# A change to a kernel

A Trainium2 kernel in raw Bass. Each change is traced through the code before it is run; then its result is given, and at the end why.

## The inputs

From the reference program:

~~~python
kernel_name = 'mk_xattn_seq_d2_seqx_r4_21ef65'
~~~

The reference program's inputs, by name, type and shape:

~~~text
x: float32 [4, 512, 320]
ctx_2048: float32 [4, 1024, 512]
fside_S_0: float32 [512]
L0_xattn_W_q: float32 [320, 320]
L0_xattn_W_k: float32 [512, 320]
L0_xattn_W_v: float32 [512, 320]
L0_xattn_W_k_ip: float32 [512, 320]
L0_xattn_W_v_ip: float32 [512, 320]
L0_xattn_W_out: float32 [320, 320]
L0_xattn_b_out: float32 [320]
L1_xattn_Wq: float32 [320, 320]
L1_xattn_Wk: float32 [320, 512]
L1_xattn_Wv: float32 [320, 512]
L1_xattn_Wk_ip: float32 [320, 512]
L1_xattn_Wv_ip: float32 [320, 512]
L1_xattn_Wo: float32 [320, 320]
L1_xattn_bo: float32 [320]
~~~

## The kernel

This version passes the check below. Parts that the changes do not touch are left out, as marked.

~~~python
import math
from collections import Counter, deque
from contextlib import ExitStack
import concourse.bass as bass
from concourse import mybir
ALU = mybir.AluOpType
ACT = mybir.ActivationFunctionType
F32 = mybir.dt.float32
F32R = mybir.dt.float32r
BF16 = mybir.dt.bfloat16
AX_X = mybir.AxisListType.X
P = 128
HEADS = 20
GROUP = 2
# ... lines 15 to 26 left out
VCOLS = 2 * VH
SEG = 256
# ... lines 29 to 38 left out
BATCHES, PARTS = 4, 2
B, SQ, D, E, T = BATCHES * PARTS, 512 // PARTS, 320, 512, 1024
DH = D // HEADS
SCALE = float(DH) ** -0.5
NM = -(-D // P)
NE = E // P
NT = T // P
ST = SQ // P
HS = HEADS * ST
NG = HEADS // GROUP
MW = [min(P, D - P * m) for m in range(NM)]
UNITS = [(layer, b) for layer in range(2) for b in range(B)]
UNIT_KEYS = 2
NU = NT // UNIT_KEYS
# ... lines 53 to 58 stand in the diff
    def add(layer, i):
        k, r = divmod(i, PER_GROUP)
        x = (layer * B + k // NG, k % NG)
        if x not in number:
            number[x] = len(groups)
            groups.append(x)
        units.append((number[x], x[0], x[1] * GROUP + r // NU, r % NU))
# ... lines 66 to 71 left out
class Pause:
    def __init__(self, count):
        self.count = count
class Order:
    def __init__(self):
        self.steps, self.count, self.nth = [], Counter(), {}
        self.job, self.bank, self.bank_turn, self.before = {}, {}, {}, {}
        self.banks = deque(["spare", "score1", "av0", "acc0", "acc1", "acc2", "acc3"])
        self.latest_job = dict.fromkeys(self.banks, -1)
        self.note = {}
    def add(self, *step):
        self.steps.append(step)
        self.nth[step] = self.count[step[0]]
        self.count[step[0]] += 1
    def open_job(self, *key):
        self.banks.rotate(-1)
        bank = self.banks[0]
        self.job[key] = len(self.job)
        self.bank[key] = bank
        self.before[key] = self.latest_job[bank]
        self.latest_job[bank] = self.job[key]
        return self.job[key]
def plan():
# ... lines 95 to 99 left out
    for n, (g, _, _, _) in enumerate(chunks):
# ... lines 101 to 106 left out
    windows = [upper[i] for i in range(0, len(upper), WINDOW)] + list(range(tail, len(chunks), WINDOW))
    window_at = {n: w for w, n in enumerate(windows)}
    def window_of(n):
        return max(w for w, at in enumerate(windows) if at <= n)
    def phase(n):
# ... lines 112 to 118 stand in the diff
            pieces.append((slot_no[0] + 2, step))
    def drain():
        while pieces:
            o.add(*pieces.popleft()[1])
# ... lines 123 to 125 left out
    def split(u, m, key):
        settle()
        i = done["splits"]
        done["splits"] += 1
        o.add("split", u, m, key, i)
        def first():
            o.add("split_hi", u, m, key, i)
        later.append((now[0] + 1, first))
        def lower():
            o.add("lower", u, m, key, i)
            done["part"][i % 2] += 1
# ... lines 137 to 148 stand in the diff
        def x_split():
            o.note["x_split", u] = done["x_in"]
            o.add("x_split", u)
            put_off(*[("x_split_lo", u, i) for i in range(2)])
        def q_task(m):
            def go():
                drain()
                job = o.open_job("q", u, m)
                for k in range(NM):
                    o.add("q", u, m, k)
                    if k < NM - 1:
                        yield
                done["x_in"] = job
                split(u, m, ("q", u, m))
# ... lines 163 to 171 stand in the diff
            o.note["kv_loads", u] = max(done["w"], done["ctx"])
            o.add("kv_loads", u)
            if u == B:
                o.add("edge_loads", u)
        tasks = [loads, Pause(3)]
# ... lines 177 to 258 left out
    def close(u):
        layer, b = UNITS[u]
        def fuse():
            drain()
# ... lines 263 to 272 left out
            pass
        fusing = [fuse, idle] + [fuse_exp(i) for i in range(4)] + [idle] + [fuse_probs(i) for i in range(3)]
# ... lines 275 to 288 stand in the diff
            def go():
                o.open_job("turn", u, m)
                steps = ST + 1 if layer == 0 else 1
                for k in range(steps):
                    o.add("turn", u, m, k)
                    if k < steps - 1:
# ... lines 295 to 298 left out
        tasks += [lambda m=m: residual(m) for m in range(NM)]
        tasks += [(ST + 1 if layer == 0 else 1, turn(m)) for m in range(NM)]
# ... lines 301 to 316 stand in the diff
                current.clear()
            return
# ... lines 319 to 342 left out
        layer = UNITS[u][0]
# ... lines 344 to 352 left out
    def turn_head(u, h):
        if h == 0:
# ... lines 355 to 361 stand in the diff
    wq_loads()
    x_loads()
    wq_split()
    x_split()
# ... lines 366 to 380 left out
    while rest or top:
        drain()
# ... lines 383 to 389 left out
    drain()
    o.add("tokens", 0, c)
    settle()
    drain()
    jobs, under_way = [], {}
    def add_job(tasks, deadline, side="q"):
        jobs.append([deadline, deque(tasks), side, 0])
    blocks_seen = []
    def last_block(m):
        if ("finish", LAST - 1, NM - 1, NM - 1) not in o.nth:
            urgent.append((now[0] + 4, lambda: last_block(m)))
            return
        put_off(*[("combine_block", LAST, m, i) for i in range(4)])
        blocks_seen.append(m)
        if blocks_seen != list(range(m + 1)):
# ... lines 405 to 418 stand in the diff
    def last_close():
        o.open_job("turn", LAST, NM - 1)
        for m in range(NM):
            o.open_job("finish", LAST, m)
        for m in range(NM):
            for k in range(NM - 1):
                o.add("finish", LAST, m, k)
        drain()
# ... lines 427 to 429 left out
    def unit_done(u):
        layer, b = UNITS[u]
# ... lines 432 to 443 left out
        else:
            first, second = close(u)
# ... lines 446 to 451 left out
    def job_tasks(g):
        weight = [{"lead": 16, "woven": 20, "tail": 4}[phase(n)] for n in windows]
        total, rate = 0, 0
        for d, tasks, _, ready in sorted(jobs, key=lambda x: x[0]):
# ... lines 456 to 459 left out
        while True:
            first = {}
# ... lines 462 to 477 left out
    bank_ended = {}
    for m in range(1, NM):
# ... lines 480 to 485 stand in the diff
    agenda, top_agenda, latest_at = {}, {}, {}
    for g in range(1, groups):
# ... lines 488 to 495 left out
        tasks = maxima(g)
# ... lines 497 to 515 left out
        _, u, h, c = chunks[n]
# ... lines 517 to 530 left out
        for _ in range(limit):
# ... lines 532 to 561 left out
    second = top_agenda.pop(0)
# ... lines 563 to 567 left out
        layer, b = UNITS[u]
# ... lines 569 to 650 left out
def cross_attention_pair(nc, a, out):
    o, seq, chunks, tail = plan()
    nth, job, bank_of, before, note = o.nth, o.job, o.bank, o.before, o.note
# ... lines 654 to 681 left out
    ctx = ExitStack()
    with ctx:
        def sb(name, shape, dt=F32):
            return ctx.enter_context(nc.sbuf_tensor(name, shape, dt))
        def psum(name):
            return ctx.enter_context(nc.psum_tensor(name, [P, 512], F32))
        def sem(name):
            return ctx.enter_context(nc.semaphore(name))
# ... lines 690 to 695 left out
        x1_scr = scratch("x1_scr", (B, D, SQ), F32)
# ... lines 697 to 699 left out
        ip_rows = sb("ip_rows", [P, 1])
        text_rows = sb("text_rows", [P, 1])
# ... lines 702 to 713 stand in the diff
        tok_stage = sb("tok_stage", [P, 2, E])
        tok_v = sb("tok_v", [P, NT, 2, SEG + 2 * VCOLS], F32R)
        tok_lo = sb("tok_lo", [P, NT, E], F32R)
        q_ring = sb("q_ring", [102, RING, GROUP, SQ], BF16)
# ... lines 718 to 748 left out
        v_block = sb("v_block", [HEADS * IP, 2, D])
        attn = sb("attn", [P, ST, HEADS, DH])
        w4 = sb("w4", [P, HS * IP])
        small = sb("small", [P, 6, HS])
        FUSED, TURNED = HS * IP, NM * SQ
# ... lines 754 to 759 stand in the diff
        acc = [bank[f"acc{i}"] for i in range(4)]
        score = [bank[name] for name in score_name]
        s_row_f = sem("row_const_loaded")
        s_row_cast = sem("row_const_cast")
        s_row_scr = sem("row_scr_stored")
# ... lines 765 to 780 stand in the diff
        s_v = [sem(f"v_ring_loaded{i}") for i in range(V_SLOTS)]
        s_copied = sem("values_out_of_psum")
# ... lines 783 to 786 left out
        s_xout = [sem(f"x_out_stored{i}") for i in range(NM)]
# ... lines 788 to 790 left out
        s_bg = sem("job_in_psum")
# ... lines 792 to 818 left out
        s_iprep = sem("ip_rep_done")
        s_first_v = sem("first_values_copied")
# ... lines 821 to 828 stand in the diff
        close0 = {s[1]: i for i, s in enumerate([s for s in o.steps if s[0] == "fuse_root"])}
        comb_base, comb_here, base = {}, {}, 0
        for s in o.steps:
# ... lines 832 to 843 left out
        v_nth = {key: i for i, key in enumerate([key for key in job if key[0] == "v"])}
        vc_nth = {key: i for i, key in enumerate([key for key in v_nth if UNITS[key[1]][0] == 0])}
        close_nth, x_split_done, splits_seen = {}, {}, 0
        out_side_free, side_job = {}, [None, None]
        for s in o.steps:
            kind = s[0]
# ... lines 850 to 855 stand in the diff
                side_job[s[2] % 2] = job[s]
            if s in rows_out:
# ... lines 858 to 864 stand in the diff
            who = "rows" if key[0] == "max_rows" else "other"
            here[who] += 1
            out_of_psum.append((s_rows if who == "rows" else s_free, here[who]))
        def columns_of(key):
            if key[0] == "q":
                return 0, SQ
# ... lines 871 to 891 left out
            return UNITS[u][1] // PARTS
        def queries_of(u):
# ... lines 894 to 906 stand in the diff
            return slice(0, P) if m < NM - 1 else high_rows
        def rows_of_split(key):
            return slice(0, P if key[0] == "k" else MW[key[2]])
# ... lines 910 to 912 left out
        for g, (u, gi) in enumerate(seq):
# ... lines 914 to 926 left out
        block = ctx.enter_context(nc.Block())
        @block.tensor
        def _(e):
            def bank_free(*key):
                name = bank_of[key]
                if before[key] >= 0:
                    e.wait_ge(*out_of_psum[before[key]])
# ... lines 934 to 939 stand in the diff
                if kind == "score":
                    n = s[1]
# ... lines 942 to 949 left out
                    elif score_name[n] == "acc1":
                        e.wait_ge(s_sq, ST * heads_passed - 1)
# ... lines 952 to 956 left out
                elif kind == "mix":
# ... lines 958 to 962 left out
                    first, last = c == 0, c == NT - 1
# ... lines 964 to 972 left out
                    if first:
                        turn = ST * heads0[n] + s2
# ... lines 975 to 993 left out
                    mm = e.matmul(out_b[:, t0:t0 + SEG], p_lo, tok_v[0:kk, c, 1 - seg, VCOLS:VCOLS + SEG], start=False, stop=False)
                    if last:
                        e.matmul(out_a[:, 0:SEG + VCOLS], p_hi, tok_v[0:kk, c, seg, v_lo:v_lo + SEG + VCOLS], start=False, stop=True)
                        mm = e.matmul(out_b[:, t0:t0 + SEG], p_hi, tok_v[0:kk, c, 1 - seg, VCOLS:VCOLS + SEG], start=False, stop=True)
# ... lines 998 to 1001 left out
                elif kind == "av1":
# ... lines 1003 to 1006 left out
                    weights, n_out, queries = [], [], []
# ... lines 1008 to 1026 left out
                    for k in range(UNIT_KEYS):
                        mm = e.matmul(both[0:n_out[k], 0:SQ], weights[k], prob_lo[:, ps, queries[k]], start=False,
                                      stop=r == 0 and k == 0 or r == NU - 1 and k == 1, skip_group_check=r > 0 or k > 0)
                    mm.then_inc(s_main, 1)
                elif kind == "max":
# ... lines 1032 to 1036 left out
                    e.matmul(bg[:, :], q_ring[0:96, slot, j, st * P:(st + 1) * P],
                             k_ring[0:96, slot, j, half * 512:(half + 1) * 512], start=True, stop=True).then_inc(s_bg, 1)
                elif kind == "max_rows":
# ... lines 1040 to 1046 left out
                    for r in range(MR):
                        mm = e.matmul(bg[0:n_rows, r * P:(r + 1) * P], row_parts[:, layer, r, 0:n_rows], ident_bf[:], start=True, stop=True)
                    mm.then_inc(s_bg, 1)
                elif kind == "q":
                    _, u, m, k = s
# ... lines 1052 to 1065 stand in the diff
                    _, u, m, half, k = s
                    layer, t0 = UNITS[u][0], 512 * half
                    key = ("k", u, m, half)
                    lo, hi = columns_of(key)
# ... lines 1070 to 1075 left out
                    mm = e.matmul(bank[bank_of[key]][:, lo:hi], (w_ip if layer else w_text)[:, k, columns_to_rows(m)], ctx_t[:, k, t0 + lo:t0 + hi],
                                  start=(k == 0), stop=(k == NE - 1))
                    if k == NE - 1:
                        mm.then_inc(s_bg, 1)
                elif kind == "edge":
# ... lines 1081 to 1083 left out
                    lo, hi = columns_of(key)
# ... lines 1085 to 1088 left out
                    mm = e.matmul(bank[bank_of[key]][0:w, lo:hi], (w_text if layer else w_ip)[:, k, P * m:P * m + w], edge_ctx[layer][:, k, :],
# ... lines 1090 to 1092 left out
                elif kind == "ip_norm":
# ... lines 1094 to 1097 left out
                    for k in range(NE):
                        mm = e.matmul(bg[:, 0:IP], ones[:], ip_sq[:, k, :], start=(k == 0), stop=(k == NE - 1))
                    mm.then_inc(s_bg, 1)
                elif kind == "ip_values":
# ... lines 1102 to 1105 left out
                    for k in range(NE):
                        mm = e.matmul(bg[0:HEADS * IP, 0:D], ip_rep[:, k, :, :].rearrange("p h n -> p (h n)"),
                                      v_weights(u)[1][:, k, :], start=(k == 0), stop=(k == NE - 1))
                    mm.then_inc(s_bg, 1)
                elif kind == "v":
# ... lines 1111 to 1124 left out
                    mm = e.matmul(bank[bank_of[key]][0:w, 0:cols], ctx_t[:, k, c * P:c * P + w], wt[:, k, 0:cols],
# ... lines 1126 to 1128 left out
                elif kind == "turn_head":
# ... lines 1130 to 1133 left out
                    for st in range(ST):
                        mm = e.transpose(bg[:, st * P:st * P + w], out_rows[0:w, side, st * P:(st + 1) * P], ident[0:w, 0:w])
                    mm.then_inc(s_bg, 1)
                elif kind == "probs_rows":
# ... lines 1138 to 1140 left out
                    for st in range(ST):
                        mm = e.transpose(bg[0:HEADS * IP, st * P:(st + 1) * P], fused[:, st * HEADS * IP:(st + 1) * HEADS * IP], ident[:])
                    mm.then_inc(s_bg, 1)
                elif kind == "turn":
# ... lines 1145 to 1148 left out
                    if k == 0:
                        e.wait_ge(s_comb, comb_base[u] + (5 * (m + 1) if u == LAST else COMBINED[layer]))
# ... lines 1151 to 1155 left out
                    if layer == 1:
                        for st in range(ST):
                            mm = e.transpose(bg[:, st * P:(st + 1) * P], fl[st], ident[:])
                        mm.then_inc(s_bg, 1)
                    elif k == 0:
                        e.matmul(bg[:, 0:SQ], v_block[:, batch_of(u) % 2, cols], probs_t, start=True, stop=True)
                    else:
                        st = k - 1
                        mm = e.matmul(bg[:, st * P:(st + 1) * P], fl[st], ident[:], start=False, stop=True, skip_group_check=True)
                        if st == ST - 1:
                            mm.then_inc(s_bg, 1)
                elif kind == "finish":
                    _, u, m, k = s
                    layer, w, key = UNITS[u][0], MW[m], ("finish", u, m)
                    if u == LAST and m == 0:
                        e.wait_ge(*out_of_psum[job["turn", u, k]])
# ... lines 1172 to 1184 stand in the diff
                    heads_passed += 1
        @block.scalar
        def _(e):
            sq_count = 0
            for s in o.steps:
# ... lines 1190 to 1202 left out
                elif kind == "mix":
                    n, s2, k = s[1:]
                    g, u, h, r = chunks[n]
                    if r == NU - 1 and k == 1:
# ... lines 1207 to 1214 left out
                        e.activation(val_raw[:, sq_count % 4, :], acc[2 * s2 + v_turn[g] % 2][:, at:at + VCOLS], ACT.Copy).then_inc(s_copied, 1)
                        if sq_count:
                            e.wait_ge(s_sq, sq_count)
                        e.activation(squares.rearrange("p (x y) -> p x y", x=2),
# ... lines 1219 to 1236 stand in the diff
                    rows = slice(96, 96 + 3 * (layer + 1))
                    e.wait_ge(s_bg, job[s] + 1)
                    e.activation(q_ring[rows, slot, :, :].rearrange("p j t -> p (j t)"), bank[bank_of[s]][rows, :], ACT.Copy).then_inc(s_rows, 1)
                elif kind == "tokens":
# ... lines 1241 to 1244 left out
                    e.activation(tok_v[:, c, :, VCOLS:VCOLS + SEG], tok_stage[:, c % 2, :].rearrange("p (x y) -> p x y", x=2),
                                 ACT.Copy).then_inc(s_tokhi, 1)
                elif kind == "v_first":
# ... lines 1248 to 1251 left out
                    for j in range(GROUP):
                        at = j * (VCOLS + SEG)
                        e.activation(tok_v[:, s[1], 0, at:at + VCOLS], v_stage.bitcast(F32)[:, i % 2, j, :], ACT.Copy).then_inc(s_first_v, 1)
                elif kind == "l1_rows":
# ... lines 1256 to 1258 left out
                    if s in out_side_free:
                        e.wait_ge(s_bg, out_side_free[s] + 1)
                    e.activation(out_rows[0:2 * V1, h % 2, :], bank[out_name[u, h]][0:2 * V1, 0:SQ], ACT.Copy).then_inc(s_out, 1)
# ... lines 1262 to 1268 left out
                elif kind == "fuse_root":
                    u = s[1]
                    e.wait_ge(s_sq, ST * heads0[head_end[u, HEADS - 1] + 1])
                    e.activation(small[:, 3, :], sum_sq[:, u % 2, :, :].rearrange("p s h -> p (s h)"), ACT.Sqrt).then_inc(s_f_root, 1)
                elif kind == "fuse_probs" and s[2] == 0:
                    e.wait_ge(s_fx, 9 * close0[s[1]] + 9)
# ... lines 1275 to 1284 stand in the diff
                    e.wait_ge(s_row_f, 32)
                    for layer in range(2):
# ... lines 1287 to 1300 left out
                elif kind == "low":
                    n = s[1]
                    if not on_pool[n]:
                        ps, es = n % P_SLOTS, n % E_SLOTS
                        e.wait_ge(s_exp, n + 1)
                        e.tensor_tensor(prob_lo[:, ps, :], prob[:, es, :], prob_hi.bitcast(F32)[:, ps, :],
                                        ALU.subtract).then_inc(s_low[0], 1)
# ... lines 1308 to 1399 left out
                elif kind == "values":
                    n, s2 = s[1:]
                    g, u, h, r = chunks[n]
                    turn = ST * heads0[n] + s2
# ... lines 1404 to 1427 left out
                elif kind == "neg":
# ... lines 1429 to 1436 left out
                    part = row_parts[:, layer, :, 96:96 + 3 * (layer + 1)].rearrange("p r (k i) -> p i k r", i=3)
# ... lines 1438 to 1440 left out
                elif kind == "neg_parts":
# ... lines 1442 to 1444 left out
                    part = row_parts[:, layer, :, 96:96 + 3 * (layer + 1)].rearrange("p r (k i x) -> p i k r x", i=3, x=1)
# ... lines 1446 to 1458 left out
                elif kind == "turn_head":
                    _, u, h = s
                    src = bank[bank_of[s]][:, 0:SQ].rearrange("p (s v) -> p s v", v=P)
# ... lines 1462 to 1517 left out
                elif kind == "fuse_exp":
# ... lines 1519 to 1542 left out
                    else:
# ... lines 1544 to 1546 left out
                        e.tensor_tensor(fu, fu, bc(nrm, IP), ALU.subtract).then_inc(s_fx, 1)
                elif kind == "fuse_probs":
# ... lines 1549 to 1558 left out
                    elif piece == 2:
                        mask = mask_s[:, ST * (UNITS[u][1] % PARTS):ST * (UNITS[u][1] % PARTS) + ST]
                        e.wait_ge(s_fp, i0 + 2)
                        e.tensor_tensor(n2s, n2s, mask.rearrange("p (s o) -> p s o", o=1).broadcast_to([P, ST, HEADS]), ALU.mult).then_inc(s_fp, 1)
                        e.wait_ge(s_fp, i0 + 3)
                        e.tensor_tensor(fu, fu, bc(n2, IP), ALU.mult).then_inc(s_fp, 1)
# ... lines 1565 to 1577 stand in the diff
                    e.wait_ge(s_bg, job[key] + 1)
                    turned = bank[bank_of[key]][w, 0:SQ]
                    e.tensor_copy(o_t[0][w, m, :], turned).then_inc(s_turned, 1)
                    e.wait_ge(s_turned, turn_nth[u, m] + 1)
                    e.tensor_tensor(o_t[1][w, m, :], turned, o_t[0].bitcast(F32)[w, m, :], ALU.subtract).then_inc(s_free, 1)
                elif kind == "finish" and s[3] == NM - 1:
                    _, u, m, _ = s
                    layer, w, key = UNITS[u][0], MW[m], ("finish", u, m)
                    e.wait_ge(s_bg, job[key] + 1)
# ... lines 1587 to 1589 left out
                    e.scalar_tensor_tensor(x_res[0:w, m, :], bank[bank_of[key]][0:w, 0:SQ], bias[0:w, layer, m:m + 1], x_res[0:w, m, :],
                                           ALU.add, ALU.add).then_inc(s_free, 1)
        @block.gpsimd
        def _(e):
            for s in o.steps:
                kind = s[0]
                if kind == "low":
                    n = s[1]
                    if on_pool[n]:
                        ps, es = n % P_SLOTS, n % E_SLOTS
                        e.wait_ge(s_exp, n + 1)
                        e.tensor_tensor(prob_lo[:, ps, :], prob[:, es, :], prob_hi.bitcast(F32)[:, ps, :],
                                        ALU.subtract).then_inc(s_low[1], 1)
# ... lines 1603 to 1614 left out
                elif kind == "v_hi":
# ... lines 1616 to 1620 left out
                    if UNITS[u][0] == 1:
                        e.tensor_tensor(st[:, :, DH:2 * DH], v_f[0:w, i % 2, 0:D].rearrange("p (h d) -> p h d", d=DH),
                                        stf[:, :, 0:DH], ALU.subtract).then_inc(s_v3, 1)
                    else:
                        e.tensor_tensor(v_pairs[:, i % 2, :, 0:4:3, 0:DH], v_f[:, i % 2, 0:D].rearrange("p (x j d) -> p x j d", j=2, d=DH),
                                        v_pairs.bitcast(F32)[:, i % 2, :, 1:3, 0:DH], ALU.subtract).then_inc(s_v3, 1)
                elif kind == "tokens":
                    _, b, c = s
                    e.wait_ge(s_tokhi, NT * b + c + 1)
                    e.tensor_tensor(tok_lo[:, c, :].rearrange("p (x y) -> p x y", x=2),
                                    tok_stage[:, c % 2, :].rearrange("p (x y) -> p x y", x=2),
                                    tok_v.bitcast(F32)[:, c, :, VCOLS:VCOLS + SEG], ALU.subtract).then_inc(s_toklo, 1)
        @block.sync
        def _(e):
            for s in o.steps:
# ... lines 1636 to 1642 left out
                elif kind == "constants":
                    e.dma_start(ident[:], a["ident"]).then_inc(s_const, 16)
# ... lines 1645 to 1670 stand in the diff
                    if note[s] >= 0:
                        e.wait_ge(s_bg, note[s] + 1)
                    first = UNITS[u][1] == 0
                    if layer == 0 or first:
                        e.dma_start(w_text[:, :, 0:D], a[f"wk{layer}"].rearrange("(c p) n -> p c n", p=P)).then_inc(s_wk[0], 16)
# ... lines 1676 to 1697 left out
                elif kind == "lower":
# ... lines 1699 to 1701 left out
                    rows = slice(P * m, P * m + n_rows)
# ... lines 1703 to 1746 left out
                elif kind == "load_v":
                    g = s[1]
                    u, gi = seq[g]
                    layer, h0, turn = UNITS[u][0], gi * GROUP, v_turn[g]
# ... lines 1751 to 1755 left out
                    for j in range(GROUP):
                        c0 = (h0 + j) * VCOLS
                        if layer == 0:
                            at = j * (VCOLS + SEG)
                            e.dma_start(tok_v.bitcast(F32)[:, :, turn % 2, at:at + VCOLS],
                                        v_scr[u // PARTS, 0:NT, :, c0:c0 + VCOLS].rearrange("b p v -> p b v")).then_inc(s_v0[turn % 2], 16)
                        else:
                            col = j * (NT + 1) * V1
                            e.dma_start(v_ring.bitcast(F32)[:, turn % V_SLOTS, col:col + (NT + 1) * V1].rearrange("p (b v) -> p b v", v=V1),
                                        v_scr[u // PARTS, :, :, c0:c0 + V1].rearrange("b p v -> p b v")).then_inc(s_v[turn % V_SLOTS], 16)
                elif kind == "fetch":
# ... lines 1767 to 1769 left out
                    e.dma_start(tok_stage[:, c % 2, :], a["ctx"][b, c * P:(c + 1) * P, :]).then_inc(s_tok[c % 2], 16)
                elif kind == "load_bias":
                    for layer in range(2):
                        for m in range(NM):
                            e.dma_start(bias[0:MW[m], layer, m:m + 1], a[f"b{layer}"][P * m:P * m + MW[m], :]).then_inc(s_bias, 16)
                elif kind == "residual":
                    _, u, m = s
                    layer, b = UNITS[u]
                    w, nth_close = MW[m], close_nth[u]
# ... lines 1779 to 1785 stand in the diff
                    _, u, m, _ = s
                    layer, b = UNITS[u]
                    w = MW[m]
                    e.wait_ge(*out_of_psum[job["finish", u, m]])
                    dst = x1_scr[b] if layer == 0 else out[batch_of(u)][:, queries_of(u)]
                    e.dma_start(dst[P * m:P * m + w, :], x_res[0:w, m, :]).then_inc(s_xout[m], 16)
# ... lines 1792 to 1796 left out
            for m in range(NM):
                e.wait_ge(s_xout[m], 16 * 2 * B)
def kernel(**inputs):
# ... lines 1800 to 1804 left out
    B, S, D = x.shape
    T = c.shape[1]
# ... lines 1807 to 1819 left out
    for name, key in (("wq", "W_q"), ("wk", "W_k"), ("wv", "W_v"), ("wkip", "W_k_ip"), ("wvip", "W_v_ip"),
                      ("wo", "W_out")):
        arrays[name + "0"] = np.ascontiguousarray(f["L0_xattn_" + key])
    for name, key in (("wq", "Wq"), ("wk", "Wk"), ("wv", "Wv"), ("wkip", "Wk_ip"), ("wvip", "Wv_ip"), ("wo", "Wo")):
# ... lines 1824 to 1832 left out
~~~

## The check

Each version is built for the chip and then run in the instruction-level simulator with its race detector on. The run must end, and the outputs must be finite and agree with the reference within bounds. A version can fail by a data race, a semaphore race, a deadlock, NaN or inf, wrong values, a read of memory that it has not written, or a refusal by the build. The simulator fills memory that was never written with NaN and refuses most reads of bytes that still belong to an earlier tile. The race detector takes semaphore waits and drains, with what follows from them, as order. Queue order serves between TensorE's matmuls and transposes, except in the row-tile case below; on another engine it does not order a compute instruction's write after an earlier compute instruction's read, whatever the distance. It also counts as data races, when nothing orders them, two engines on one PSUM bank and 32-partition quadrant, reads included; two matmuls from different row tiles of one tiling mode into one bank and quadrant; and two Pool instructions in which different Q7 cores both read or both write the same 16 partitions, the cores being counted from each operand's start partition. A wait on an engine's compute instruction covers its earlier compute instructions. Most reads of SBUF or PSUM bytes last written under another tensor's name are refused, padding included.

## Change 1, to the kernel above

~~~diff
--- before.py
+++ after.py
@@ -53,6 +53,8 @@
 LAST = 2 * B - 1
 BLOCKS = [(P * m // DH, (P * m + MW[m]) // DH) for m in range(NM)]
 PER_GROUP = GROUP * NU
+HI_TILE, LO_TILE = (0, 1, 4), (2, 3)
+WEIGHTS = ("wq0", "wo0", "wq1", "wo1")
 def unit_sequence():
     groups, number, units = [], {}, []
     total = B * NG * PER_GROUP
@@ -112,7 +114,7 @@
         return "lead" if n < woven else "woven" if n < tail else "tail"
     now = [0]
     later, urgent, topq, bgq, current = deque(), deque(), deque(), deque(), []
-    done = dict(part=[0, 0], splits=0, vst=0, xout=[0] * NM, ctx=-1, x_in=-1, wo=-1, w=-1)
+    done = dict(part=[0, 0], splits=0, vst=0, xout=[0] * NM, ctx=-1, x_in=-1, w=-1)
     pieces, slot_no = deque(), [0]
     def put_off(*steps):
         for step in steps:
@@ -137,12 +139,6 @@
             o.note[{"edge": "k"}.get(key[0], key[0]) + "_split", u, m] = tuple(done["part"])
         later.append((now[0] + (2 if phase(now[0]) == "lead" else 3), lower))
     def project_q(u):
-        def w_loads():
-            o.add("wq_loads", u)
-        def w_split():
-            o.note["wq_split", u] = done["x_in"]
-            o.add("wq_split", u)
-            put_off(*[("wq_split_lo", u, i) for i in range(2)])
         def x_loads():
             o.note["x_loads", u] = tuple(done["xout"])
             o.add("x_loads", u)
@@ -163,9 +159,16 @@
             return go
         q = [(NM, q_task(m)) for m in range(NM)]
         if UNITS[u][0] == 0:
-            return [w_loads, x_loads, Pause(1), w_split, x_split, Pause(1)] + q
+            return [x_loads, Pause(2), x_split, Pause(1)] + q
         first, second = close(u - B)
-        return [w_loads] + first + [w_split] + second + [lambda: None, x_split, Pause(1)] + q
+        return first + second + [lambda: None, x_split, Pause(1)] + q
+    def weights(name):
+        def loads():
+            o.add("w_loads", name)
+        def split():
+            o.add("w_split", name)
+            put_off(*[("w_split_lo", name, i) for i in range(2)])
+        return [loads, Pause(2), split, drain]
     def project_kv(u):
         layer = UNITS[u][0]
         def loads():
@@ -275,14 +278,7 @@
         def probs_rows():
             o.open_job("probs_rows", u)
             o.add("probs_rows", u)
-        def w_loads():
-            o.add("wo_loads", u)
-        def w_split():
-            drain()
-            o.note["wo_split", u] = done["wo"]
-            o.add("wo_split", u)
-            put_off(*[("wo_split_lo", u, i) for i in range(2)])
-        tasks = [w_split]
+        tasks = [drain]
         if layer == 0:
             tasks.append(probs_rows)
         def turn(m):
@@ -301,16 +297,15 @@
         def finish(m):
             def go():
                 drain()
-                job = o.open_job("finish", u, m)
+                o.open_job("finish", u, m)
                 for k in range(NM):
                     o.add("finish", u, m, k)
                     if k < NM - 1:
                         yield
-                done["wo"] = job
                 done["xout"][m] += 1
             return go
         tasks += [(NM, finish(m)) for m in range(NM)]
-        return [w_loads] + (fusing if layer == 0 else []) + [Pause(1)], tasks
+        return (fusing if layer == 0 else []) + [Pause(1)], tasks
     def run_step():
         if current:
             if next(current[0], "end") == "end":
@@ -355,7 +350,8 @@
             drain()
         o.open_job("turn_head", u, h)
         o.add("turn_head", u, h)
-    wq_loads, x_loads, _, wq_split, x_split, _, *first_q = project_q(0)
+    x_loads, _, x_split, _, *first_q = project_q(0)
+    wq_loads, _, wq_split, _ = weights("wq0")
     kv_loads, _, *first_kv = project_kv(0)
     first_k, first_v_loads, first_v = first_kv[:3 * NM], first_kv[3 * NM], first_kv[3 * NM + 2:]
     o.add("row_const")
@@ -405,14 +401,10 @@
             raise RuntimeError(blocks_seen)
         if m < NM - 1:
             urgent.append((now[0] + 7, lambda: last_turn(m)))
-        if m == 0:
-            o.add("wo_loads", LAST)
     def last_turn(m):
         drain()
         o.open_job("turn", LAST, m)
         o.add("turn", LAST, m, 0)
-        if m == 0:
-            close(LAST)[1][0]()
         if m == NM - 2:
             for x in range(NM):
                 o.add("residual", LAST, x)
@@ -480,6 +472,7 @@
         first = window_of(loads_from.get(m * P // (GROUP * DH), 0))
         add_job([first_q[m]], first)
         add_job(first_k[3 * m:3 * m + 3], first, "kv")
+    add_job([t for name in WEIGHTS[1:] for t in weights(name)], 12, "w")
     add_job(project_q(1), due_of(1))
     add_job(project_kv(B), due_of(B), "kv")
     add_job(project_kv(PARTS), due_of(PARTS), "kv")
@@ -702,12 +695,9 @@
         head_block = sb("head_block", [HEADS * IP, D])
         mask_s = sb("mask_s", [P, PARTS * ST])
         bias = sb("bias", [P, 2, NM])
-        w_o = [sb("w_o_hi", [P, NM, D], F32R), sb("w_o_lo", [P, NM, D], F32R)]
-        w_q = [sb("w_q_hi", [P, NM, D], F32R), sb("w_q_lo", [P, NM, D], F32R)]
-        w_q_raw, w_o_raw = sb("w_q_raw", [P, NM, D]), sb("w_o_raw", [P, NM, D])
+        w_parts = {name: sb(f"{name}_parts", [P, len(HI_TILE + LO_TILE), D], F32R) for name in WEIGHTS}
         w_text = sb("w_text", [P, NE, D + IP])
         w_ip = sb("w_ip", [P, NE, D])
-        x_raw = sb("x_raw", [P, NM, SQ])
         x_in = [sb("x_in_hi", [P, NM, SQ], F32R), sb("x_in_lo", [P, NM, SQ], F32R)]
         o_t = [sb("o_t_hi", [P, NM, SQ], F32R), sb("o_t_lo", [P, NM, SQ], F32R)]
         ctx_t = sb("ctx_t", [P, NE, T])
@@ -754,6 +744,7 @@
         closing = sb("closing", [P, FUSED + SQ + TURNED])
         fused, probs_t = closing[:, 0:FUSED], closing[0:HEADS * IP, FUSED:FUSED + SQ]
         x_res = closing[:, FUSED + SQ:FUSED + SQ + TURNED].rearrange("p (m s) -> p m s", m=NM)
+        w_raw = [attn[:].rearrange("p s h d -> p (s h d)").rearrange("p (k n) -> p k n", k=NM - 1), closing[:, 0:D]]
         acc_all = ctx.enter_context(nc.psum_tensor("acc", [P, 4, 512], F32))
         bank = {f"acc{i}": acc_all[:, i, :] for i in range(4)}
         bank.update({name: psum(name) for name in ("score0", "score1", "av0", "spare")})
@@ -765,16 +756,16 @@
         s_const = sem("constants_loaded")
         s_mem = sem("memsets_done")
         s_x = sem("x_loaded")
-        s_wq = sem("wq_loaded")
+        s_w = sem("w_loaded")
         s_wk = [sem("wk_text_loaded"), sem("wk_ip_loaded")]
         s_ctx = [sem(f"ctx_half{i}_loaded") for i in range(2)]
         s_edge = sem("edge_ctx_loaded")
         s_wv = sem("wv_loaded")
-        s_wo = sem("wo_loaded")
         s_bias = sem("bias_loaded")
-        s_hi = {name: sem(f"{name}_hi_done") for name in ("wq", "x", "wo")}
-        s_lo = {name: sem(f"{name}_lo_done") for name in ("wq", "x", "wo")}
+        s_whi, s_wlo = sem("w_hi_done"), sem("w_lo_done")
+        s_xhi, s_xlo = sem("x_hi_done"), sem("x_lo_done")
         s_turned = sem("o_t_hi_done")
+        s_turned_twice = sem("o_t_hi_in_other_half")
         s_tok = [sem(f"tok_loaded{i}") for i in range(2)]
         s_qk = [sem(f"qk_ring_loaded{i}") for i in range(RING)]
         s_v0 = [sem(f"v_beside_tokens_loaded{i}") for i in range(2)]
@@ -821,8 +812,7 @@
         s_pad = sem("unused_rows_zeroed")
         x_nth = {s[1]: i for i, s in enumerate([s for s in o.steps if s[0] == "x_split"])}
         unit_nth = {s[1]: i for i, s in enumerate([s for s in o.steps if s[0] == "x_loads"])}
-        wq_nth = {s[1]: i for i, s in enumerate([s for s in o.steps if s[0] == "wq_loads"])}
-        wo_nth = {s[1]: i for i, s in enumerate([s for s in o.steps if s[0] == "wo_loads"])}
+        w_nth = {s[1]: i for i, s in enumerate([s for s in o.steps if s[0] == "w_loads"])}
         turn_nth = {s[1:3]: i for i, s in enumerate([s for s in o.steps if s[0] == "turn" and s[3] == (ST if UNITS[s[1]][0] == 0 else 0)])}
         kv_unit_nth = {s[1]: i for i, s in enumerate([s for s in o.steps if s[0] == "kv_loads"])}
         split_i = {s[3]: s[4] for s in o.steps if s[0] == "split"}
@@ -850,6 +840,8 @@
             if kind == "residual":
                 close_nth.setdefault(s[1], len(close_nth))
                 x_split_done[s] = splits_seen
+            elif kind == "x_loads":
+                x_split_done[s] = splits_seen
             elif kind == "x_split":
                 splits_seen += 1
             elif kind == "turn_head":
@@ -858,7 +850,6 @@
                 side = chunks[s[1]][2] % 2
                 if side_job[side] is not None:
                     out_side_free[s] = side_job[side]
-        raw_before = dict(zip(list(unit_nth)[1:], unit_nth))
         v_unit_nth = {s[1]: i for i, s in enumerate([s for s in o.steps if s[0] == "v_loads"])}
         out_of_psum, here = [], Counter()
         for key in job:
@@ -894,13 +885,12 @@
             at = SQ * (UNITS[u][1] % PARTS)
             return slice(at, at + SQ)
         COMBINED = (4, 8)
-        LOW_SPLITS = {"wq_split_lo": "wq_split", "x_split_lo": "x_split", "wo_split_lo": "wo_split"}
-        SPLITS = {"wq_split": ("wq", w_q_raw, w_q, wq_nth), "x_split": ("x", x_raw, x_in, x_nth), "wo_split": ("wo", w_o_raw, w_o, wo_nth)}
-        LOADED = {"wq": s_wq, "x": s_x, "wo": s_wo}
         HALF = P - MW[NM - 1]
         low_rows, high_rows = slice(0, MW[NM - 1]), slice(HALF, P)
-        def rows_of_chunks(name, x):
-            return [x[:, 0:NM - 1, :], x[high_rows if name == "wo" else low_rows, NM - 1, :]]
+        def x_pieces(x):
+            return [x[:, 0:NM - 1, :], x[low_rows, NM - 1, :]]
+        def shared_rows(name):
+            return (low_rows, high_rows) if name[1] == "q" else (high_rows, low_rows)
         def columns_to_rows(m):
             return slice(P * m, P * m + P) if m < NM - 1 else slice(D - P, D)
         def rows_in_psum(m):
@@ -934,6 +924,10 @@
                 if name in ("acc2", "acc3") and heads_passed:
                     e.wait_ge(s_sq, ST * heads_passed)
                 return bank[name]
+            def products_of(k):
+                if k < NM - 1:
+                    return (HI_TILE[k], 0), (LO_TILE[k], 0), (HI_TILE[k], 1)
+                return (HI_TILE[k], 0), (HI_TILE[k], 1)
             heads_passed = 0
             for s in o.steps:
                 kind = s[0]
@@ -1052,14 +1046,16 @@
                     w = MW[m]
                     if k == 0:
                         if m == 0:
-                            e.wait_ge(s_lo["wq"], 2 * wq_nth[u] + 2)
-                            e.wait_ge(s_lo["x"], 2 * x_nth[u] + 2)
+                            e.wait_ge(s_wlo, 2 * w_nth[f"wq{UNITS[u][0]}"] + 2)
+                            e.wait_ge(s_xhi, 3 * x_nth[u] + 3)
+                            e.wait_ge(s_xlo, 2 * x_nth[u] + 2)
                             if u == 0:
-                                e.wait_ge(s_pad, 4)
+                                e.wait_ge(s_pad, 1)
                         bank_free("q", u, m)
-                    for i, (wj, xj) in enumerate(((0, 0), (1, 0), (0, 1))):
-                        mm = e.matmul(bank[bank_of["q", u, m]][0:w, 0:SQ], w_q[wj][:, k, P * m:P * m + w], x_in[xj][:, k, :],
-                                      start=k == 0 and i == 0, stop=k == NM - 1 and i == 2)
+                    w_q = w_parts[f"wq{UNITS[u][0]}"]
+                    for wj, xj in products_of(k):
+                        mm = e.matmul(bank[bank_of["q", u, m]][0:w, 0:SQ], w_q[:, wj, P * m:P * m + w], x_in[xj][:, k, :],
+                                      start=(wj, xj) == (0, 0), stop=k == NM - 1 and xj == 1)
                     if k == NM - 1:
                         mm.then_inc(s_bg, 1)
                 elif kind == "k":
@@ -1172,13 +1168,15 @@
                     if k == 0:
                         if u < LAST:
                             e.wait_ge(*out_of_psum[job["turn", u, NM - 1]])
-                        e.wait_ge(s_lo["wo"], 2 * wo_nth[u] + 2)
+                        e.wait_ge(s_wlo, 2 * w_nth[f"wo{layer}"] + 2)
                         if u == 0:
-                            e.wait_ge(s_pad, 8)
+                            e.wait_ge(s_pad, 2)
                         bank_free(*key)
-                    for i, (wj, oj) in enumerate(((0, 0), (1, 0), (0, 1))):
-                        mm = e.matmul(bank[bank_of[key]][0:w, 0:SQ], w_o[wj][:, k, P * m:P * m + w], o_t[oj][:, k, :],
-                                      start=k == 0 and i == 0, stop=k == NM - 1 and i == 2)
+                    if k == NM - 1 and m == 0:
+                        e.wait_ge(s_turned_twice, turn_nth[u, NM - 1] // NM + 1)
+                    for wj, oj in products_of(k):
+                        mm = e.matmul(bank[bank_of[key]][0:w, 0:SQ], w_parts[f"wo{layer}"][:, wj, P * m:P * m + w], o_t[oj][:, k, :],
+                                      start=(wj, oj) == (0, 0), stop=k == NM - 1 and oj == 1)
                     if k == NM - 1:
                         mm.then_inc(s_bg, 1)
                 if kind == "mix" and s[2] == 1 and s[3] == 1 and chunks[s[1]][3] == NU - 1:
@@ -1219,18 +1217,25 @@
                                      acc_all[:, 2 * s2:2 * s2 + 2, t0:t0 + SEG], ACT.Square,
                                      accum_out=sum_sq[:, u % 2, s2, h:h + 1]).then_inc(s_sq, 1)
                         sq_count += 1
-                elif kind in SPLITS:
-                    name, raw, (hi, lo), nth_of = SPLITS[kind]
+                elif kind == "w_split":
+                    parts, rows = w_parts[s[1]], shared_rows(s[1])[0]
+                    e.wait_ge(s_w, 16 * NM * (w_nth[s[1]] + 1))
+                    e.activation(parts[:, 0:NM - 1, :], w_raw[0], ACT.Copy).then_inc(s_whi, 1)
+                    e.activation(parts[rows, HI_TILE[-1], :], w_raw[1][rows, :], ACT.Copy).then_inc(s_whi, 1)
+                elif kind == "x_split":
                     u = s[1]
-                    if name == "x" and UNITS[u][0] == 1:
-                        raw = x_res
+                    if UNITS[u][0] == 1:
                         e.wait_ge(*out_of_psum[job["finish", u - B, NM - 1]])
                     else:
-                        e.wait_ge(LOADED[name], 16 * NM * ((unit_nth if name == "x" else nth_of)[u] + 1))
+                        e.wait_ge(s_x, 16 * NM * (unit_nth[u] + 1))
                     if note[s] >= 0:
                         e.wait_ge(s_bg, note[s] + 1)
-                    for h, f in zip(rows_of_chunks(name, hi), rows_of_chunks(name, raw)):
-                        e.activation(h, f, ACT.Copy).then_inc(s_hi[name], 1)
+                    for hi, raw in zip(x_pieces(x_in[0]), x_pieces(x_res)):
+                        e.activation(hi, raw, ACT.Copy).then_inc(s_xhi, 1)
+                    e.activation(x_in[0][high_rows, NM - 1, :], x_res[low_rows, NM - 1, :], ACT.Copy).then_inc(s_xhi, 1)
+                elif kind == "turn" and s[2:] == (NM - 1, ST if UNITS[s[1]][0] == 0 else 0):
+                    e.wait_ge(s_turned, turn_nth[s[1:3]] + 1)
+                    e.activation(o_t[0][low_rows, NM - 1, :], o_t[0].bitcast(F32)[high_rows, NM - 1, :], ACT.Copy).then_inc(s_turned_twice, 1)
                 elif kind == "max_rows":
                     g = s[1]
                     layer, slot = UNITS[seq[g][0]][0], ring_of(g)
@@ -1275,10 +1280,8 @@
                     e.activation(fused, fused, ACT.Exp).then_inc(s_f_exp, 1)
         @block.vector
         def _(e):
-            for x in (*w_q, *x_in):
-                e.memset(x.bitcast(F32)[high_rows, NM - 1, :], 0.0).then_inc(s_pad, 1)
-            for x in (*w_o, *o_t):
-                e.memset(x.bitcast(F32)[low_rows, NM - 1, :], 0.0).then_inc(s_pad, 1)
+            for x, rows in ((x_in[1], high_rows), (o_t[1], low_rows)):
+                e.memset(x.bitcast(F32)[rows, NM - 1, :], 0.0).then_inc(s_pad, 1)
             for s in o.steps:
                 kind = s[0]
                 if kind == "row_const":
@@ -1565,13 +1568,18 @@
                 elif kind == "probs_rows":
                     e.wait_ge(s_bg, job[s] + 1)
                     e.tensor_copy(probs_t, bank[bank_of[s]][0:HEADS * IP, 0:SQ]).then_inc(s_free, 1)
-                elif kind in LOW_SPLITS:
+                elif kind == "w_split_lo":
+                    _, name, i = s
+                    parts, high, (hi_rows, lo_rows) = w_parts[name], w_parts[name].bitcast(F32), shared_rows(name)
+                    e.wait_ge(s_whi, 2 * w_nth[name] + i + 1)
+                    if i == 0:
+                        e.tensor_tensor(parts[:, LO_TILE[0]:LO_TILE[0] + NM - 1, :], w_raw[0], high[:, 0:NM - 1, :], ALU.subtract).then_inc(s_wlo, 1)
+                    else:
+                        e.tensor_tensor(parts[lo_rows, HI_TILE[-1], :], w_raw[1][hi_rows, :], high[hi_rows, HI_TILE[-1], :], ALU.subtract).then_inc(s_wlo, 1)
+                elif kind == "x_split_lo":
                     _, u, i = s
-                    name, raw, (hi, lo), nth_of = SPLITS[LOW_SPLITS[kind]]
-                    if name == "x" and UNITS[u][0] == 1:
-                        raw = x_res
-                    e.wait_ge(s_hi[name], 2 * nth_of[u] + i + 1)
-                    e.tensor_tensor(rows_of_chunks(name, lo)[i], rows_of_chunks(name, raw)[i], rows_of_chunks(name, hi.bitcast(F32))[i], ALU.subtract).then_inc(s_lo[name], 1)
+                    e.wait_ge(s_xhi, 3 * x_nth[u] + i + 1)
+                    e.tensor_tensor(x_pieces(x_in[1])[i], x_pieces(x_res)[i], x_pieces(x_in[0].bitcast(F32))[i], ALU.subtract).then_inc(s_xlo, 1)
                 elif kind == "turn" and s[3] == (ST if UNITS[s[1]][0] == 0 else 0):
                     _, u, m, _ = s
                     w, key = rows_in_psum(m), ("turn", u, m)
@@ -1645,26 +1653,24 @@
                     e.dma_start(head_block[:], a["head_block"]).then_inc(s_const, 16)
                     e.dma_start(ip_rows[:], a["ip_rows"]).then_inc(s_const, 16)
                     e.dma_start(mask_s[:], a["mask"]).then_inc(s_const, 16)
-                elif kind == "wq_loads":
-                    u = s[1]
-                    if wq_nth[u]:
-                        e.wait_ge(s_lo["wq"], 2 * wq_nth[u])
+                elif kind == "w_loads":
+                    name = s[1]
+                    if w_nth[name]:
+                        e.wait_ge(s_wlo, 2 * w_nth[name])
                     for m in range(NM):
-                        e.dma_start(w_q_raw[0:MW[m], m, :], a[f"wq{UNITS[u][0]}"][P * m:P * m + MW[m], :]).then_inc(s_wq, 16)
-                elif kind == "wo_loads":
-                    u = s[1]
-                    if wo_nth[u]:
-                        e.wait_ge(s_lo["wo"], 2 * wo_nth[u])
-                    for m in range(NM):
-                        e.dma_start(w_o_raw[rows_in_psum(m), m, :], a[f"wo{UNITS[u][0]}"][P * m:P * m + MW[m], :]).then_inc(s_wo, 16)
+                        to = w_raw[0][:, m, :] if m < NM - 1 else w_raw[1][shared_rows(name)[0], :]
+                        e.dma_start(to, a[name][P * m:P * m + MW[m], :]).then_inc(s_w, 16)
                 elif kind == "x_loads":
                     u = s[1]
                     layer, b = UNITS[u]
                     src = a["xT"][batch_of(u)][:, queries_of(u)]
-                    if unit_nth[u]:
-                        e.wait_ge(s_lo["x"], 2 * x_nth[raw_before[u]] + 2)
+                    if x_split_done[s]:
+                        e.wait_ge(s_xhi, 3 * x_split_done[s])
+                        e.wait_ge(s_xlo, 2 * x_split_done[s])
                     for m in range(NM):
-                        e.dma_start(x_raw[0:MW[m], m, :], src[P * m:P * m + MW[m], :]).then_inc(s_x, 16)
+                        if note[s][m]:
+                            e.wait_ge(s_xout[m], 16 * note[s][m])
+                        e.dma_start(x_res[0:MW[m], m, :], src[P * m:P * m + MW[m], :]).then_inc(s_x, 16)
                 elif kind == "kv_loads":
                     u = s[1]
                     layer = UNITS[u][0]
@@ -1779,7 +1785,8 @@
                     e.wait_ge(s_comb, comb_base[u] + (5 if u == LAST else COMBINED[layer]))
                     if nth_close:
                         e.wait_ge(s_xout[m], 16 * nth_close)
-                        e.wait_ge(s_lo["x"], 2 * x_split_done[s])
+                        e.wait_ge(s_xhi, 3 * x_split_done[s])
+                        e.wait_ge(s_xlo, 2 * x_split_done[s])
                     src = a["xT"][batch_of(u)][:, queries_of(u)] if layer == 0 else x1_scr[b]
                     e.dma_start(x_res[0:w, m, :], src[P * m:P * m + w, :]).then_inc(s_res[m], 16)
                 elif kind == "finish" and s[3] == NM - 1:
~~~

### Trace

1. Hunks in order.
 - Constants: `HI_TILE`, `LO_TILE`, `WEIGHTS`; `wo` leaves `done`.
 - Plan: per-unit weight loads go. `weights(name)` adds `w_loads`, `w_split` and two `w_split_lo`, four names in all; `x_loads` stays per layer-0 unit. `close` loses its weight steps, and `last_block`/`last_turn` lose theirs. A job with deadline 12, side `"w"`, carries wo0, wq1, wo1.
 - SBUF: `w_parts` (four `[P,5,320]`) replaces `w_o`, `w_q`, the raw tiles and `x_raw`. `w_raw` lies over `attn` and `closing[:,0:320]`; raw x uses `x_res`.
 - Semaphores: `s_w`, `s_whi`, `s_wlo`, `s_xhi`, `s_xlo`, `s_turned_twice`; `s_pad` now reaches 2.
 - Tables: `w_nth`, `x_split_done` for `x_loads`, `shared_rows`, `x_pieces`.
 - PE: `products_of`. ACT: `w_split`, three-piece `x_split`, a copy at the last turn. DVE: two memsets, new low splits. SP: new loads and waits.

2. Shapes. D=320, so NM=3, MW=[128,128,64], SQQ per unit is SQ=256, ST=2. `low_rows` is 0:64, `high_rows` 64:128. `attn` has 2*20*16=640 columns, which is `[P,2,320]` for `w_raw[0]`. `closing[:,0:320]` must stay below `x_res`, which starts at FUSED+256, at least 256. Does 320 reach it? FUSED = 40*IP, and IP is not printed here, so 296 or more is needed: IP≥2 gives 80+256=336. IP=1 would give 296 and overlap. The factored `p (h n)` uses and the separate IP axis do not fix IP. With IP≥2 the ranges are disjoint.

3. Space. Removed per partition: four `[3,320]` fp32 at 3840, two raw at 3840, `x_raw` 3072, total 26112 bytes. Added: 4*5*320*4=25600. The total shrinks by 512 bytes.

4. Are the products still right? For k=0 the pairs are (0,0),(2,0),(0,1); k=1 gives (1,0),(3,0),(1,1); k=2 gives (4,0),(4,1). For q, tile 4 holds w_hi on rows 0:64 and w_lo on 64:128. `x_in[0][:,2]` has x_hi on both halves; `x_in[1][:,2]` has x_lo low and zero high. The sum is w_hi·x_hi + w_lo·x_hi + w_hi·x_lo, the same three terms. `start=(wj,xj)==(0,0)` is true only at k=0, first; `stop` only at (4,1). One first matmul clears the bits, as the Trainium skill's PSUM page asks.

5. For `finish`, chunk 2 arrives on rows 64:128 because `columns_to_rows(2)` is 192:320. `shared_rows("wo…")` is (high, low): hi weights at 64:128, lo at 0:64. `o_t[0]` high is copied to low by ACT, and `o_t[1]` low is zero. The terms match.

6. Written before read? Tile 4: ACT writes `parts[rows, 4, :]`, DVE writes `parts[lo_rows, 4, :]`. Tiles 0,1 come from ACT and 2,3 from DVE (`LO_TILE[0]:+2`). `w_raw[1]` is read only on the rows the DMA wrote. `x_in[1]` high comes from memset 1, awaited by `s_pad, 1`; `o_t[1]` low by `s_pad, 2`. No unwritten byte is found.

7. Cross-partition operands: ACT reads 0:64 and writes 64:128, and the reverse for `o_t`. DVE's `tensor_tensor` has both inputs on `hi_rows`, with only the output elsewhere. The VectorE page's hang rule concerns two inputs in different quadrants; these agree, so it is not met.

8. Weight counts. Orders 0..3: `w_loads` n waits `s_wlo ≥ 2n`; ACT waits `s_w ≥ 48(n+1)`: 48, 96, 144, 192. Can later DMAs fill an earlier count? The next loads start only after both low splits, which follow both ACT copies through `s_whi` 2n+1 and 2n+2. No mixing. PE waits 2n+2.

9. x counts. Split n raises `s_xhi` by 3 and `s_xlo` by 2. DVE waits 3n+1 and 3n+2; PE waits 3n+3 and 2n+2, so the third ACT copy is covered. ACT's overwrite of `x_in` waits `note[s]`, the last q job; DVE inherits that through `s_xhi`.

10. `x_res` is now shared by layer-0 raw x. `x_loads` waits `3*x_split_done`, `2*x_split_done`, and `s_xout[m] ≥ 16*note[s][m]`. Unit 0 skips all. A later one waits for every planned earlier split (readers on ACT and DVE) and every finished store. `residual` waits on the same splits, whose ACT side waited `s_x`, ordering the two DMAs. Could an `x_loads` fall between a residual and its finish? Both sit in jobs of side `"q"`, which already shares `x_res` between layer-1 splits and closes; the scheduler lines are left out.

11. `o_t` copy. ACT waits `s_turned ≥ turn_nth+1` for m=2, after DVE wrote the high half. PE waits `s_turned_twice ≥ turn_nth//3+1` at m=0, k=2: unit order n gives (3n+2)//3+1 = n+1. Prior readers of the low half: DVE's write waited `s_bg` for this turn, issued after the earlier finishes; the TensorE page has matmuls complete in program order. The next unit's DVE write over ACT's source follows a finish that waited `s_turned_twice`. For LAST, k=0,1 of each m precede turn 2; only k=2 reads chunk 2, starting with m=0.

12. Deadlock? ACT's new wait at a turn depends on PE and DVE work at that same step. `x_loads` on SP waits on splits planned before; q tasks `drain()` put-off lows first. No cycle appears in printed lines.

13. `w_raw` over `attn` and `fused`: are weights done before the first close writes them? `w_loads` has no wait against combine or fuse steps, so all rests on the plan: wo0, wq1, wo1 must be planned before unit 0's close. Deadline 12 against unit 0's ten groups, with sorted deadlines, points that way; close work carries later deadlines. The job lines and `attn` writers are left out. For the reverse order, the queue does not order a close's DVE writes after the split reads, but DVE's own waits do: it waits on its later increments, `s_comb` before it writes `attn` and `s_fx` before it writes `fused`, and these cover the earlier split reads.

14. Removed waits: `s_lo["wq"]`, `s_lo["wo"]` and the `wo_split` note guarded rewritten weight tiles; each tile is now written once. The `raw_before` wait is replaced by step 10.

15. No fault follows from printed lines. The riskiest access is the `w_raw` load over `attn`/`closing`, closed only by `add_job(..., 12, "w")` placing it before the first close. Should that placement fail, a data race would come first. The forecast is a pass.

Verdict before the run: it passes the check (chance of passing: 73 in 100).

### Result

The version passed the check. It also gave the right result on a Trainium2 chip.

## Why change 1 passed

A near version failed with a data race:

~~~text
PsumBankConflict: PSUM bank conflict (core 0): Activation READ(score1) and the earlier DVE READ(score1) both use PSUM bank 5, partitions 64-95, and nothing orders them: the earlier instruction is DVE instruction #617 and engine Activation is only synchronized with DVE instructions through #613.
Prior Instruction I-42534 : DVE TensorCopy wait:S[job_in_psum]>=172 out=[dt.float32r@o_t_hi_set+49664:[[768, 64], [1, 256]]] in=[dt.float32@score1_set+32768:[[512, 64], [1, 256]]]  update:S[o_t_hi_done]++1
[cut]
~~~

From that version to this one:

~~~diff
--- before.py
+++ after.py
@@ -1173,4 +1173,6 @@
                             e.wait_ge(s_pad, 2)
                         bank_free(*key)
+                    if k == NM - 1 and m == 0:
+                        e.wait_ge(s_turned_twice, turn_nth[u, NM - 1] // NM + 1)
                     for wj, oj in products_of(k):
                         mm = e.matmul(bank[bank_of[key]][0:w, 0:SQ], w_parts[f"wo{layer}"][:, wj, P * m:P * m + w], o_t[oj][:, k, :],
@@ -1233,7 +1235,6 @@
                     e.activation(x_in[0][high_rows, NM - 1, :], x_res[low_rows, NM - 1, :], ACT.Copy).then_inc(s_xhi, 1)
                 elif kind == "turn" and s[2:] == (NM - 1, ST if UNITS[s[1]][0] == 0 else 0):
-                    key = s[0:3]
-                    e.wait_ge(s_bg, job[key] + 1)
-                    e.activation(o_t[0][low_rows, NM - 1, :], bank[bank_of[key]][high_rows, 0:SQ], ACT.Copy).then_inc(s_turned_twice, 1)
+                    e.wait_ge(s_turned, turn_nth[s[1:3]] + 1)
+                    e.activation(o_t[0][low_rows, NM - 1, :], o_t[0].bitcast(F32)[high_rows, NM - 1, :], ACT.Copy).then_inc(s_turned_twice, 1)
                 elif kind == "max_rows":
                     g = s[1]
@@ -1587,6 +1588,4 @@
                     e.tensor_copy(o_t[0][w, m, :], turned).then_inc(s_turned, 1)
                     e.wait_ge(s_turned, turn_nth[u, m] + 1)
-                    if m == NM - 1:
-                        e.wait_ge(s_turned_twice, turn_nth[u, m] // NM + 1)
                     e.tensor_tensor(o_t[1][w, m, :], turned, o_t[0].bitcast(F32)[w, m, :], ALU.subtract).then_inc(s_free, 1)
                 elif kind == "finish" and s[3] == NM - 1:
~~~

The easiest place to break is the extra copy of the turned high part into the low half of `o_t[0]`. DVE reads the same PSUM bank twice at that step, in `e.tensor_copy(o_t[0][w, m, :], turned)` and in the subtract after it.

The near version let ACT read `bank[bank_of[key]][high_rows, 0:SQ]` after only `e.wait_ge(s_bg, job[key] + 1)`. That orders ACT's read after PE, not against DVE's TensorCopy; DVE waited `s_turned_twice` only before the subtract. The message names the pair: DVE TensorCopy, instruction #617, into `o_t_hi`, and an ACT read of `score1`, bank 5, partitions 64-95, synchronized with DVE only through #613. The rule, in the stated check and on the PSUM page, is that two engines may not be on one bank and 32-partition quadrant together, reads included; that page measured the collision as a hardware error.

Here ACT waits `s_turned` at `turn_nth[s[1:3]] + 1`, raised by that very TensorCopy, and reads `o_t[0].bitcast(F32)[high_rows, NM - 1, :]` in SBUF. ACT never touches the bank at this step, so the later DVE subtract needs no wait on ACT. PE then waits `s_turned_twice` directly, since DVE's `s_free` no longer implies ACT's copy is finished.

The trace in hindsight. Step 11 decided it: the `s_turned` wait orders ACT's copy after DVE's write, and `s_turned_twice`, (3n+2)//3+1 = n+1, guards PE. It did not remark that the SBUF source keeps ACT off DVE's PSUM bank, which is what the near version got wrong.

The counts of steps 3 and 8 recompute: 26112 and 25600 bytes, 48 to 192 on `s_w`. Three other steps slip. Step 2's "296 or more is needed" is wrong: `x_res` must start at 320 or later, and 296 is only where `IP` = 1 would put it. Step 10 says that `residual` waits on the splits, but those waits stand under `if nth_close:`, so the first close skips them and waits only on `s_comb`. Step 14 calls the `s_lo["wq"]` and `s_lo["wo"]` waits removed guards of rewritten weight tiles; on SP they guarded the raw tiles, on PE they told that the splits were done, and `s_wlo` now stands in both places. The guards that went were the notes of `wq_split` and `wo_split`.

Step 2 left `IP` open, and steps 10, 12 and 13 rested on left-out scheduling. In step 13 the ordering drawn from deadline 12, and "close work carries later deadlines", are guesses. `first = window_of(...)`, passed to `add_job`, shows that a deadline is a window's number, so setting 12 against ten groups mixes units; `WINDOW` and the deadlines of the closes are not printed. The pass settles these doubts for this plan in the simulator; the chip run showed a right result.

To carry over. When a second engine is added to take a copy of a PSUM result, check that it is ordered against every other engine's read of that bank and quadrant, or reads the SBUF copy after its writer's semaphore. Then check that the consumer waits on the new copy itself, on a later compute instruction or drain of the engine that made it, or on a later increment of an engine that has waited for it.
